# Cross-attention phase: early activation-table warm-up on the Scalar engine and a new order for the residual accumulator loads on the Sync queue

A Trainium2 kernel in raw Bass, reviewed for correctness before it was run.

## The reference

~~~python
import numpy as np
import jax
import jax.numpy as jnp
def _softmax(x, axis=-1):
    return jax.nn.softmax(x, axis=axis)
def _gelu(x):
    return jax.nn.gelu(x, approximate=True)
def _silu(x):
    return jax.nn.silu(x)
def _sigmoid(x):
    return jax.nn.sigmoid(x)
def _layernorm(x, axis=-1, eps=1e-05):
    m = jnp.mean(x, axis=axis, keepdims=True)
    v = jnp.var(x, axis=axis, keepdims=True)
    return (x - m) / jnp.sqrt(v + eps)
def _scatter_add(tgt, idx, src, axis=0):
    return tgt.at[idx].add(src)
def _segment_sum(src, seg, n):
    return jax.ops.segment_sum(src, seg, n)
kernel_name = 'mk_decoder_preln_d1_seqx_r4_86ef7a'
def setup_inputs(seed: int=0):
    np.random.seed(seed)
    _w = jnp.asarray
    def _rec_inputs():
        import jax
        import jax.numpy as jnp
        _rk = jax.random.key(seed)
        x = 7.22e-05 + 1 * jax.random.normal(jax.random.fold_in(_rk, 1), (16, 128, 1024), jnp.float32)
        _lenS = 128 - jax.random.randint(jax.random.fold_in(_rk, 7), (16,), 0, max(1, 128 // 4) + 1, jnp.int32)
        _lenS2 = 128 - jax.random.randint(jax.random.fold_in(_rk, 8), (16,), 0, max(1, 128 // 4) + 1, jnp.int32)
        _ctx_4096P = jax.random.normal(jax.random.fold_in(_rk, 11), (16, 16, 1024), jnp.float32)
        _ctx_4096c = jax.random.dirichlet(jax.random.fold_in(_rk, 511), 0.3 * jnp.ones((16,), jnp.float32), (16, 128))
        _ctx_4096t = jnp.einsum('bsk,bkd->bsd', _ctx_4096c, _ctx_4096P)
        _ctx_4096t = _ctx_4096t * jax.lax.rsqrt(jnp.mean(jnp.square(_ctx_4096t)) + 1e-12) * 0.953939
        ctx_4096 = 4.13588e-05 + 0.999923 * (_ctx_4096t + 0.3 * jax.random.normal(jax.random.fold_in(_rk, 611), (16, 128, 1024), jnp.float32))
        return (x, ctx_4096)
    x, ctx_4096 = _rec_inputs()
    def _L0_attn_setup():
        import jax, jax.numpy as jnp
        import numpy as np
        SEQ, BATCH, HIDDEN = (512, 1, 1024)
        NUM_HEADS, NUM_KV_HEADS, HEAD_DIM = (32, 8, 128)
        Q_PER_GROUP = NUM_HEADS // NUM_KV_HEADS
        TOTAL_PROJ = NUM_KV_HEADS * (Q_PER_GROUP + 2) * HEAD_DIM
        key = jax.random.key(seed)
        k1, k2, k3 = jax.random.split(key, 3)
        tokens = jax.random.normal(k1, (SEQ, BATCH, HIDDEN), dtype=jnp.float32)
        weight_qkv = jax.random.normal(k2, (TOTAL_PROJ, HIDDEN), dtype=jnp.float32) * (2.0 / (TOTAL_PROJ + HIDDEN)) ** 0.5
        weight_proj = jax.random.normal(k3, (HIDDEN, NUM_HEADS * HEAD_DIM), dtype=jnp.float32) * (2.0 / (HIDDEN + NUM_HEADS * HEAD_DIM)) ** 0.5
        return {'tokens': tokens, 'weight_qkv': weight_qkv, 'weight_proj': weight_proj}
    _L0_attn_all = _L0_attn_setup()
    _L0_attn_in = {k: v for k, v in _L0_attn_all.items() if k in ('weight_qkv', 'weight_proj')}
    del _L0_attn_all
    def _L0_xattn_setup():
        import jax, jax.numpy as jnp
        import numpy as np
        import math
        D_MODEL = 256
        NHEAD = 16
        MAX_SUP = 4
        DK = D_MODEL // NHEAD
        DM = D_MODEL * MAX_SUP
        B, S = (2, 256)
        key = jax.random.key(seed)
        ks = jax.random.split(key, 12)
        std = 0.02
        inp = {'q': jax.random.normal(ks[0], (B, S, DM), jnp.float32), 'k': jax.random.normal(ks[1], (B, S, DM), jnp.float32), 'v': jax.random.normal(ks[2], (B, S, DM), jnp.float32), 'Wq': jax.random.normal(ks[3], (DM, DM), jnp.float32) * std, 'bq': jnp.zeros((DM,), jnp.float32), 'Wk': jax.random.normal(ks[4], (DM, DM), jnp.float32) * std, 'bk': jnp.zeros((DM,), jnp.float32), 'Wv': jax.random.normal(ks[5], (DM, DM), jnp.float32) * std, 'bv': jnp.zeros((DM,), jnp.float32), 'interference': jax.random.normal(ks[6], (NHEAD, MAX_SUP, MAX_SUP), jnp.float32), 'amp': jnp.ones((1,), jnp.float32), 'Wo': jax.random.normal(ks[7], (DM, DM), jnp.float32) * std, 'bo': jnp.zeros((DM,), jnp.float32)}
        return inp
    _L0_xattn_all = _L0_xattn_setup()
    _L0_xattn_in = {k: v for k, v in _L0_xattn_all.items() if k in ('Wq', 'bq', 'Wk', 'bk', 'Wv', 'bv', 'interference', 'amp', 'Wo', 'bo')}
    del _L0_xattn_all
    def _L0_ffn_setup():
        import jax, jax.numpy as jnp
        import numpy as np
        IN, OUT = (1024, 1024)
        R_TOP, R_INT = (64, 4)
        R_TAIL = min(IN, OUT) - R_TOP
        B, S = (4, 256)
        key = jax.random.key(seed)
        ks = jax.random.split(key, 10)
        sc = 1.0 / np.sqrt(OUT)
        x = jax.random.normal(ks[0], (B, S, IN), jnp.float32)
        U_top = jax.random.normal(ks[1], (OUT, R_TOP), jnp.float32) * sc
        Vh_top = jax.random.normal(ks[2], (R_TOP, IN), jnp.float32) * sc
        U_tail = jax.random.normal(ks[3], (OUT, R_TAIL), jnp.float32) * sc
        Vh_tail = jax.random.normal(ks[4], (R_TAIL, IN), jnp.float32) * sc
        S_top = jnp.sort(jax.random.uniform(ks[5], (R_TOP,), jnp.float32, 1.0, 10.0))[::-1]
        S_tail = jnp.sort(jax.random.uniform(ks[6], (R_TAIL,), jnp.float32, 0.01, 1.0))[::-1]
        U_tail_r = U_tail[:, :R_INT]
        S_tail_r = S_tail[:R_INT]
        Vh_tail_r = Vh_tail[:R_INT, :]
        alpha = jnp.ones((R_TOP,), jnp.float32)
        beta = jnp.zeros((R_TOP,), jnp.float32)
        D = jnp.ones((R_INT,), jnp.float32)
        R = jnp.eye(R_INT, dtype=jnp.float32) + 0.01 * jax.random.normal(ks[7], (R_INT, R_INT), jnp.float32)
        bias = jax.random.normal(ks[8], (OUT,), jnp.float32) * 0.02
        return dict(x=x, U_top=U_top, S_top=S_top, Vh_top=Vh_top, U_tail=U_tail, S_tail=S_tail, Vh_tail=Vh_tail, U_tail_r=U_tail_r, S_tail_r=S_tail_r, Vh_tail_r=Vh_tail_r, alpha=alpha, beta=beta, D=D, R=R, bias=bias)
    _L0_ffn_all = _L0_ffn_setup()
    _L0_ffn_in = {k: v for k, v in _L0_ffn_all.items() if k in ('U_top', 'S_top', 'Vh_top', 'U_tail', 'S_tail', 'Vh_tail', 'U_tail_r', 'S_tail_r', 'Vh_tail_r', 'alpha', 'beta', 'D', 'R', 'bias')}
    del _L0_ffn_all
    return {'x': x, 'ctx_4096': ctx_4096, 'L0_attn_weight_qkv': _L0_attn_in['weight_qkv'], 'L0_attn_weight_proj': _L0_attn_in['weight_proj'], 'L0_xattn_Wq': _L0_xattn_in['Wq'], 'L0_xattn_bq': _L0_xattn_in['bq'], 'L0_xattn_Wk': _L0_xattn_in['Wk'], 'L0_xattn_bk': _L0_xattn_in['bk'], 'L0_xattn_Wv': _L0_xattn_in['Wv'], 'L0_xattn_bv': _L0_xattn_in['bv'], 'L0_xattn_interference': _L0_xattn_in['interference'], 'L0_xattn_amp': _L0_xattn_in['amp'], 'L0_xattn_Wo': _L0_xattn_in['Wo'], 'L0_xattn_bo': _L0_xattn_in['bo'], 'L0_ffn_U_top': _L0_ffn_in['U_top'], 'L0_ffn_S_top': _L0_ffn_in['S_top'], 'L0_ffn_Vh_top': _L0_ffn_in['Vh_top'], 'L0_ffn_U_tail': _L0_ffn_in['U_tail'], 'L0_ffn_S_tail': _L0_ffn_in['S_tail'], 'L0_ffn_Vh_tail': _L0_ffn_in['Vh_tail'], 'L0_ffn_U_tail_r': _L0_ffn_in['U_tail_r'], 'L0_ffn_S_tail_r': _L0_ffn_in['S_tail_r'], 'L0_ffn_Vh_tail_r': _L0_ffn_in['Vh_tail_r'], 'L0_ffn_alpha': _L0_ffn_in['alpha'], 'L0_ffn_beta': _L0_ffn_in['beta'], 'L0_ffn_D': _L0_ffn_in['D'], 'L0_ffn_R': _L0_ffn_in['R'], 'L0_ffn_bias': _L0_ffn_in['bias']}
def reference(x, ctx_4096, L0_attn_weight_qkv, L0_attn_weight_proj, L0_xattn_Wq, L0_xattn_bq, L0_xattn_Wk, L0_xattn_bk, L0_xattn_Wv, L0_xattn_bv, L0_xattn_interference, L0_xattn_amp, L0_xattn_Wo, L0_xattn_bo, L0_ffn_U_top, L0_ffn_S_top, L0_ffn_Vh_top, L0_ffn_U_tail, L0_ffn_S_tail, L0_ffn_Vh_tail, L0_ffn_U_tail_r, L0_ffn_S_tail_r, L0_ffn_Vh_tail_r, L0_ffn_alpha, L0_ffn_beta, L0_ffn_D, L0_ffn_R, L0_ffn_bias):
    import jax
    import jax.numpy as jnp
    def _L0_attn_ref(tokens, weight_qkv, weight_proj):
        import jax, jax.numpy as jnp
        import numpy as np
        SEQ, BATCH, HIDDEN = (512, 1, 1024)
        NUM_HEADS, NUM_KV_HEADS, HEAD_DIM = (32, 8, 128)
        Q_PER_GROUP = NUM_HEADS // NUM_KV_HEADS
        TOTAL_PROJ = NUM_KV_HEADS * (Q_PER_GROUP + 2) * HEAD_DIM
        S, B, H = tokens.shape
        scale = 1.0 / HEAD_DIM ** 0.5
        qkv = jnp.einsum('sbh,ph->sbp', tokens, weight_qkv)
        qkv = qkv.reshape(S, B, NUM_KV_HEADS, Q_PER_GROUP + 2, HEAD_DIM)
        q = qkv[:, :, :, :Q_PER_GROUP, :].reshape(S, B, NUM_HEADS, HEAD_DIM)
        k = qkv[:, :, :, Q_PER_GROUP, :]
        v = qkv[:, :, :, Q_PER_GROUP + 1, :]
        k = jnp.repeat(k, Q_PER_GROUP, axis=2)
        v = jnp.repeat(v, Q_PER_GROUP, axis=2)
        q = q.transpose(1, 2, 0, 3)
        k = k.transpose(1, 2, 0, 3)
        v = v.transpose(1, 2, 0, 3)
        scores = jnp.einsum('bhsd,bhtd->bhst', q, k) * scale
        causal = jnp.tril(jnp.ones((S, S), dtype=bool))
        scores = jnp.where(causal, scores, jnp.finfo(scores.dtype).min)
        attn = jax.nn.softmax(scores, axis=-1)
        out = jnp.einsum('bhst,bhtd->bhsd', attn, v)
        out = out.transpose(2, 0, 1, 3).reshape(S, B, NUM_HEADS * HEAD_DIM)
        return jnp.einsum('sbe,he->sbh', out, weight_proj)
    def _L0_xattn_ref(q, k, v, Wq, bq, Wk, bk, Wv, bv, interference, amp, Wo, bo):
        import jax, jax.numpy as jnp
        import numpy as np
        import math
        D_MODEL = 256
        NHEAD = 16
        MAX_SUP = 4
        DK = D_MODEL // NHEAD
        DM = D_MODEL * MAX_SUP
        B, S = (2, 256)
        b, s, dm = q.shape
        H, M = (interference.shape[0], interference.shape[1])
        dk = dm // (H * M)
        def proj(x, W, bias):
            y = x @ W.T + bias
            y = y.reshape(b, s, H, dk, M)
            return jnp.transpose(y, (0, 2, 1, 3, 4))
        qh = proj(q, Wq, bq)
        kh = proj(k, Wk, bk)
        vh = proj(v, Wv, bv)
        def interfere(x):
            return x + 0.1 * amp[0] * jnp.einsum('bhsdi,hij->bhsdj', x, interference)
        qh, kh, vh = (interfere(qh), interfere(kh), interfere(vh))
        scores = jnp.einsum('bhqdm,bhkdm->bhqkm', qh, kh) / math.sqrt(dk)
        weights = jax.nn.softmax(scores, axis=3)
        out = jnp.einsum('bhqkm,bhkdm->bhqdm', weights, vh)
        out = jnp.transpose(out, (0, 2, 1, 3, 4)).reshape(b, s, dm)
        return out @ Wo.T + bo
    def _L0_ffn_ref(x, U_top, S_top, Vh_top, U_tail, S_tail, Vh_tail, U_tail_r, S_tail_r, Vh_tail_r, alpha, beta, D, R, bias):
        import jax, jax.numpy as jnp
        import numpy as np
        IN, OUT = (1024, 1024)
        R_TOP, R_INT = (64, 4)
        R_TAIL = min(IN, OUT) - R_TOP
        B, S = (4, 256)
        s_head = jax.nn.relu(S_top * alpha + beta)
        W_head = U_top * s_head[None, :] @ Vh_top
        W_tail = U_tail * S_tail[None, :] @ Vh_tail
        Bm = U_tail_r * S_tail_r[None, :]
        delta = Bm * jax.nn.relu(D)[None, :] @ R @ Vh_tail_r
        W_eff = W_head + W_tail + delta
        return jnp.einsum('bsi,oi->bso', x, W_eff) + bias
    x = x + _L0_attn_ref(_layernorm(x, axis=-1), L0_attn_weight_qkv, L0_attn_weight_proj)
    x = x + _L0_xattn_ref(_layernorm(x, axis=-1), ctx_4096, ctx_4096, L0_xattn_Wq, L0_xattn_bq, L0_xattn_Wk, L0_xattn_bk, L0_xattn_Wv, L0_xattn_bv, L0_xattn_interference, L0_xattn_amp, L0_xattn_Wo, L0_xattn_bo)
    x = x + _L0_ffn_ref(_layernorm(x, axis=-1), L0_ffn_U_top, L0_ffn_S_top, L0_ffn_Vh_top, L0_ffn_U_tail, L0_ffn_S_tail, L0_ffn_Vh_tail, L0_ffn_U_tail_r, L0_ffn_S_tail_r, L0_ffn_Vh_tail_r, L0_ffn_alpha, L0_ffn_beta, L0_ffn_D, L0_ffn_R, L0_ffn_bias)
    return x
_drawn_inputs = setup_inputs
def setup_inputs(seed=0):
    import zlib
    import numpy as np
    out = dict(_drawn_inputs(seed))
    spreads = {'L0_xattn_bq': (0.0, 0.8),
     'L0_xattn_bk': (0.0, 0.8),
     'L0_xattn_bv': (0.0, 0.1),
     'L0_xattn_bo': (0.0, 0.1),
     'L0_ffn_alpha': (1.0, 0.2),
     'L0_ffn_beta': (0.0, 0.644),
     'L0_ffn_D': (1.0, 0.6)}
    factors = {'L0_ffn_S_tail_r': 8.0, 'L0_ffn_bias': 6.322}
    for name, (base, spread) in spreads.items():
        noise = np.random.default_rng([zlib.crc32(name.encode()), seed]).standard_normal(out[name].shape)
        drawn = base * np.exp(spread * noise) if base else spread * noise
        out[name] = jnp.asarray(drawn.astype(out[name].dtype))
    for name, factor in factors.items():
        out[name] = (out[name] * factor).astype(out[name].dtype)
    return out
~~~

## The kernel before

This version passed the check below.

Parts that the change does not touch are left out, as marked.

~~~python
import numpy as np
import concourse.bass as bass
from concourse import mybir
from contextlib import ExitStack
F32 = mybir.dt.float32
F32R = mybir.dt.float32r
ALU = mybir.AluOpType
ACT = mybir.ActivationFunctionType
AX = mybir.AxisListType
P = 128
D = 1024
KC = D // P
HALF = 512
TOKENS = 2048
TILES = 4
BT = TILES * P
BLOCKS = TOKENS // BT
EPS = 1e-5
MASKED = -1e30
SEQ = 16
KVH = 8
QPG = 4
HD = 128
SELF_SCALE = 1.0 / HD ** 0.5
QW = 32
QUADS = P // QW
CH = D // P
SLOTS = 8
DK = 16
MS = 4
CROSS_SCALE = 1.0 / DK ** 0.5
R_TOP = 64
R_INT = 4
# ... lines 34 to 43 left out
class Constants:
    IDENT_READY = 4
    MASKS_READY = 8
    def __init__(self, nc, ctx, sems, ident, causal_t, coef, bias_qkv, eps, b_nat, inter_rows, inter_all, amp_col, s_sb, s_all, alpha, beta):
        def sb(name, shape):
            return ctx.enter_context(nc.sbuf_tensor(f"set_{name}", shape, F32))
        def sem(name):
            return sems.enter_context(nc.semaphore(f"set_{name}"))
        self.nc, self.ident, self.causal_t, self.coef = nc, ident, causal_t, coef
        self.bias_qkv, self.eps = bias_qkv, eps
        self.b_nat, self.inter_rows, self.inter_all, self.amp_col = b_nat, inter_rows, inter_all, amp_col
        self.s_sb, self.s_all, self.alpha, self.beta = s_sb, s_all, alpha, beta
# ... lines 56 to 96 left out
    def epsilon(self, dve):
        self.nc.vector.memset(self.eps[:], EPS).then_inc(self.steps, 1)
    def mixers(self, dve):
        nc, steps, coef, mix = self.nc, self.steps, self.coef, self.mix
        dve.wait_ge(self.masks_built, self.MASKS_READY)
        nc.vector.tensor_reduce(self.same_m[:], self.ident[:].rearrange("p (k j) -> p j k", j=MS), AX.X,
                                ALU.add).then_inc(steps, 1)
        for q in range(QUADS):
            rows = slice(q * QW, (q + 1) * QW)
            nc.vector.tensor_copy(self.causal_t[rows], self.causal[rows, rows])
        dve.wait_ge(self.small_loaded, 112)
        nc.vector.tensor_scalar(self.amp01[:], self.amp[:], 0.1, None, ALU.mult).then_inc(steps, 1)
        nc.vector.memset(self.same_i[:], 0.0).then_inc(steps, 1)
        dve.wait_ge(steps, 4)
        for c in range(CH):
            ins = nc.vector.scalar_tensor_tensor(self.mix_rows[:, c], self.inter[:, c], self.amp01[:], self.same_m[:],
                                                 ALU.mult, ALU.add)
        ins.then_inc(steps, 1)
        for i in range(MS):
            ins = nc.vector.memset(self.same_i[:, :, i, :, i], 1.0)
        ins.then_inc(steps, 1)
        dve.wait_ge(steps, 6)
        nc.vector.scalar_tensor_tensor(coef[:].rearrange("p c i h j -> p (c i h j)"),
                                       coef[:].rearrange("p c i h j -> p (c i h j)"), self.amp01[:],
                                       self.same_i[:].rearrange("p c i h j -> p (c i h j)"), ALU.mult, ALU.add
                                       ).then_inc(steps, 1)
        hd = self.same_hd[:].rearrange("p (h d) -> p h d", h=2)
        mv = mix[:].rearrange("p c (h j d) -> p c h j d", h=2, j=MS)
        for c in range(CH):
            for h in range(2):
                ins = nc.vector.tensor_tensor(
                    mv[:, c, h], hd[:, h].unsqueeze(1).broadcast_to([P, MS, DK]),
                    self.mix_rows[:, c].unsqueeze(2).broadcast_to([P, MS, DK]), ALU.mult)
        ins.then_inc(steps, 1)
        top = self.s_sb[0:R_TOP, 0:1]
        nc.vector.tensor_scalar(top, top, self.ab[:, 0:1], self.ab[:, 1:2], ALU.mult, ALU.add).then_inc(steps, 1)
        dve.wait_ge(steps, 9)
        nc.vector.tensor_scalar(top, top, 0.0, None, ALU.max).then_inc(steps, 1)
    COEF_READY = 7
    MIX_READY = 8
    def bias(self, pe, bias_ps):
        pe.wait_ge(self.steps, self.MIX_READY)
        pe.wait_ge(self.small_loaded, 112)
        for c in range(CH):
            ins = self.nc.tensor.matmul(bias_ps[:, c * 3:c * 3 + 3], self.mix[:, c], self.bias_raw[:, c],
                                        start=True, stop=True)
        ins.then_inc(self.bias_mixed, 1)
    def take_bias(self, dve, bias_ps, s_masked):
        dve.wait_ge(self.bias_mixed, 1)
        self.nc.vector.tensor_copy(self.bias_qkv[:].rearrange("p c w -> p (c w)"), bias_ps[:, 0:CH * 3]
                                   ).then_inc(s_masked, 1)
class NormBuffers:
    GROUPS = 2 * TILES
    def __init__(self, nc, ctx, sems, tag, eps, offset=None, halves=None):
        self.nc, self.eps, self.offset = nc, eps, offset
        def sb(name, shape, dt=F32):
            return ctx.enter_context(nc.sbuf_tensor(f"{tag}_{name}", shape, dt))
        def sem(name):
            return sems.enter_context(nc.semaphore(f"{tag}_{name}"))
        self.x = sb("x", [P, TILES, D])
        self.stats = sb("stats", [P, TILES, 12])
        self.mv = sb("mv", [P, TILES, 2])
        self.std = sb("std", [P, TILES])
        self.idle = sb("idle", [P, 1])
        self.rstd = sb("rstd", [P, TILES])
        self.xh, self.xl = halves or (sb("xh", [P, KC, BT], F32R), sb("xl", [P, KC, BT], F32R))
        self.loaded = [sem(f"x_loaded{t}") for t in range(TILES)]
        self.offset_added = sem("offset_added") if offset is not None else None
        self.stats_done = sem("stats_done")
        self.moments_done = sem("moments_done")
        self.std_done = sem("std_done")
        self.rstd_done = sem("rstd_done")
        self.normal = sem("normal")
        self.turned = sem("turned")
        self.hi_done = sem("hi_done")
        self.lo_done = sem("lo_done")
    def moments(self, dve, b, tiles=range(TILES)):
        nc = self.nc
        for t in tiles:
            dve.wait_ge(self.loaded[t], b * 16 + 16)
            if self.offset is not None:
                nc.vector.tensor_tensor(self.x[:, t], self.x[:, t], self.offset[:], ALU.add
                                        ).then_inc(self.offset_added, 1)
                dve.wait_ge(self.offset_added, b * TILES + (t + 1))
            nc.vector.bn_stats(self.stats[:, t, 0:6], self.x[:, t, 0:HALF])
            nc.vector.bn_stats(self.stats[:, t, 6:12], self.x[:, t, HALF:D]).then_inc(self.stats_done, 1)
            dve.wait_ge(self.stats_done, b * TILES + (t + 1))
            nc.vector.memset(self.idle[:], 0.0)
            nc.vector.bn_aggr(self.mv[:, t], self.stats[:, t]).then_inc(self.moments_done, 1)
    def deviations(self, act, b):
        act.wait_ge(self.moments_done, b * TILES + TILES)
        self.nc.scalar.activation(self.std[:], self.mv[:, :, 1], ACT.Sqrt, bias=self.eps[:]
                                  ).then_inc(self.std_done, 1)
    def normalise(self, dve, b):
        nc = self.nc
        dve.wait_ge(self.std_done, b + 1)
        nc.vector.reciprocal(self.rstd[:], self.std[:]).then_inc(self.rstd_done, 1)
        dve.wait_ge(self.rstd_done, b + 1)
        for t in range(TILES):
            nc.vector.tensor_scalar(self.x[:, t], self.x[:, t], self.mv[:, t, 0:1], self.rstd[:, t:t + 1],
                                    ALU.subtract, ALU.mult).then_inc(self.normal, 1)
    def turn(self, pe, b, r, ident, bank):
        t, half = r // 2, r % 2
        pe.wait_ge(self.normal, b * TILES + (t + 1))
        for k in range(4):
            ins = self.nc.tensor.transpose(bank[:, k * P:(k + 1) * P],
                                           self.x[:, t, (4 * half + k) * P:(4 * half + k + 1) * P], ident[:])
        ins.then_inc(self.turned, 1)
    def part(self, a, r):
        t, half = r // 2, r % 2
        return a[:, 4 * half:4 * half + 4, t * P:(t + 1) * P]
    def high(self, act, b, r, bank):
        act.wait_ge(self.turned, b * self.GROUPS + (r + 1))
        self.nc.scalar.activation(self.part(self.xh, r), bank[:].rearrange("p (k n) -> p k n", k=4), ACT.Copy
                                  ).then_inc(self.hi_done, 1)
    def low(self, dve, b, r, bank):
        dve.wait_ge(self.hi_done, b * self.GROUPS + (r + 1))
        self.nc.vector.tensor_tensor(self.part(self.xl, r), bank[:].rearrange("p (k n) -> p k n", k=4),
                                     f32(self.part(self.xh, r)), ALU.subtract).then_inc(self.lo_done, 1)
class Step:
    def __init__(self, b, g, par, proj=True, attn=True, nxt=True, next_g=None, cross=False, norm=False,
                 steady=True):
        self.b, self.g, self.par = b, g, par
        self.n = b * 8 + g
        self.m = self.n + (-1)
        self.proj, self.attn = proj, attn
        self.nxt = nxt
        self.next_g = g + 1 if next_g is None else next_g
        self.cross = cross
        self.norm = norm
        self.steady = steady
        self.splits = attn and not steady
        self.attn_g = 7 if cross else g + (-1)
        self.attn_b = b + (-1) if cross else b
def unrolled(first_block, step):
    first_block()
    step(Step(0, 0, 0, attn=False, steady=False))
    for b in range(BLOCKS):
        last = b == BLOCKS - 1
        for g in range(1, 7):
            step(Step(b, g, g % 2, steady=not last))
        if not last:
            step(Step(b, 7, 1, next_g=0, norm=True))
            step(Step(b + 1, 0, 0, cross=True))
    step(Step(BLOCKS - 1, 7, 1, nxt=False, steady=False))
    step(Step(BLOCKS - 1, 8, 0, proj=False, nxt=False, steady=False))
def self_attention_phase(nc, sems, ident, causal_t, coef, bias_qkv, eps, small_inputs, x_rows, wqkv, wproj, w_turned, w_folded_hi, w_folded_lo, x1,
                         s_sb, factors, factors_hi, factors_lo, halves, wh, wl, ctxT, next_w_loaded):
    U = 2 + QPG
    PR = TILES * 2
    with ExitStack() as ctx:
        def sb(name, shape, dt=F32):
            return ctx.enter_context(nc.sbuf_tensor(name, shape, dt))
        def bank(name):
            return ctx.enter_context(nc.psum_tensor(name, [P, HALF], F32))
        def sem(name):
            return sems.enter_context(nc.semaphore(name))
        ln = NormBuffers(nc, ctx, sems, "sa_ln", eps)
        acc = sb("sa_acc", [P, TILES, D])
        wraw = sb("sa_wraw", [P, 3, D])
# ... lines 257 to 263 left out
        BLK = TILES * QPG
# ... lines 265 to 276 left out
        mixed = f32(foldl[:])
        consts = Constants(nc, ctx, sems, ident, causal_t, coef, bias_qkv, eps, **small_inputs)
        u_ps = [bank(f"sa_u{i}") for i in range(2)]
        pr_ps = [bank(f"sa_pr{i}") for i in range(2)]
# ... lines 281 to 300 left out
        TURNED, TOPPED, SUMMED, INVERTED, SCALED = range(1, 6)
# ... lines 302 to 315 left out
        HEAD_MIXES = 2 * MS - 1
        MIXES = 2 * HEAD_MIXES
        FOLDS = 3 * CH
# ... lines 319 to 328 left out
        def _(sp):
# ... lines 330 to 332 left out
            def load_x(b):
                for t in range(TILES):
                    sp.dma_start(ln.x[:, t], tile_of(x_rows, b * TILES + t)).then_inc(ln.loaded[t], 16)
            def load_acc(b):
                for t in range(TILES):
                    sp.dma_start(acc[:, t], tile_of(x_rows, b * TILES + t)).then_inc(acc_loaded[t], 16)
# ... lines 339 to 354 left out
            def step(s):
# ... lines 356 to 390 left out
                if s.proj and not s.attn:
                    load_acc(0)
                if s.cross or not s.proj:
                    for t in range(TILES):
# ... lines 395 to 593 left out
        def _(act):
# ... lines 595 to 606 left out
            def step(s):
# ... lines 608 to 656 left out
                def exps():
                    if not s.attn:
                        return
                    act.wait_ge(s_shifted, m + 1)
                    nc.scalar.activation(probs[:], probs[:], ACT.Exp, scale=SELF_SCALE).then_inc(exp_done, 1)
                def high_o(q):
                    if not s.attn:
# ... lines 664 to 796 left out
def cross_attention_phase(nc, sems, ident, bias_qkv, eps, x1, ctxT, w_folded_hi, w_folded_lo, wo, k_parts, q_parts,
                          x2, x2_stored, context_halves, wh, wl, uf_hi, uf_lo, vf_hi, vf_lo, ahead_loaded,
                          w_loaded):
    PR = TILES * 2
    U = 3
    WHICH = [1, 0, 2]
    PAIRS = SLOTS // 2
    PC = P // PAIRS
    PARTS = 3
    KSTACK = 16 * PARTS * 2
    QSTACK = 16 * PARTS
    STEPS = [CrossStep(n) for n in range(BLOCKS * CH + 1)]
    TURNS = [0, 2, 4, 6, 1, 3, 5, 7]
    EARLY = 2
    DP = 32
    SH = SLOTS // 2
    VW = 2 * (DK + DP)
    with ExitStack() as ctx:
        def sb(name, shape, dt=F32):
            return ctx.enter_context(nc.sbuf_tensor(name, shape, dt))
        def psum(name, cols=HALF):
            return ctx.enter_context(nc.psum_tensor(name, [P, cols], F32))
        def sem(name):
            return sems.enter_context(nc.semaphore(name))
        ln = NormBuffers(nc, ctx, sems, "ca_ln", eps)
        acc = sb("ca_acc", [P, TILES, D])
        ch = [context_halves[0], sb("ca_ch", [P, KC, BT], F32R)]
# ... lines 824 to 877 left out
        inv_done = sem("ca_inv_done")
        o_hi = sem("ca_o_hi")
        o_split = sem("ca_o_split")
        pr_done = sem("ca_pr_done")
        x_free = sem("ca_x_free")
        x1_by_i = x1.rearrange("t p n -> (t p) n").rearrange("(j i) n -> i j n", i=SEQ)
        block = ctx.enter_context(nc.Block())
        first_banks = [x_ps[:], o_ps[:], s_ps[:, 0:HALF], s_ps[:, HALF:2 * HALF], t_ps[:, 0:HALF], t_ps[:, HALF:2 * HALF]]
        def unit_order(n, u):
            return u if n else [0, 2, 1][u]
        def pr_bank(t, half):
            return o_ps if (t, half) == (TILES - 1, 1) else x_ps
        def turn_bank(i, b):
            if b and i < EARLY:
                return o_ps[:]
            if b:
                return [x_ps, o_ps][i % 2][:]
            return first_banks[i % len(first_banks)]
        @block.sync
        def _(sp):
            def weights(u, g):
                first = CH * WHICH[u]
                sp.dma_start(f32(wh[:, u]), tile_of(w_folded_hi, g + first)).then_inc(w_loaded[u], 16)
                sp.dma_start(f32(wl[:, u]), tile_of(w_folded_lo, g + first)).then_inc(w_loaded[u], 16)
            def next_weights(s, u):
                if s.next:
                    sp.wait_ge(u_done, s.n * U + 1 + unit_order(s.n, u))
                    weights(u, s.next_g)
            def load(b, dst, sem_of_tile, ts):
                for t in ts:
                    sp.dma_start(dst[:, t], tile_of(x1_by_i, b * TILES + t)).then_inc(sem_of_tile[t], 16)
            def load_context(b, k):
                sp.wait_ge(c_split, b * KC + k)
                sp.dma_start(craw[:], tile_of(ctxT, b * KC + k)).then_inc(c_loaded, 16)
            def stack_keys(a, part):
                by_slot = part.rearrange("(r w d) n -> w d r n", w=2, d=DK)
                for w in range(2):
                    rows = slice(a * PC + w * DK, a * PC + (w + 1) * DK)
                    sp.dma_start(f32(kstack[rows, :, w]), by_slot[w]).then_inc(k_stacked, 16)
            def stack_queries(a, part):
                sp.dma_start(f32(qstack[a * PC:(a + 1) * PC]), part.rearrange("(r p) n -> p r n", p=PC)
                             ).then_inc(q_stacked, 16)
            def store_x2(s, t):
                sp.wait_ge(x_free, s.m * PR + (2 * t + 3))
                sp.dma_start(tile_of(x2, s.attn_b * TILES + t), acc[:, t]).then_inc(x2_stored[t], 16)
            def load_out(s):
                sp.wait_ge(ow_split, s.n + 1)
                sp.dma_start(owraw[:], tile_of(wo, s.g)).then_inc(owraw_loaded, 16)
            def load_acc(b, t):
                sp.wait_ge(x2_stored[t], b * 16)
                load(b, acc, acc_loaded, [t])
            load(0, ln.x, ln.loaded, range(TILES))
            for s in STEPS:
                after_closing = s.n > CH and s.g == 1
                if s.attn and s.proj:
                    next_weights(STEPS[s.m], 2)
                if after_closing:
                    store_x2(STEPS[s.m], TILES - 1)
                if s.more:
                    load_context(s.b + 1, s.g)
                if s.proj:
                    if s.attn:
                        load_out(s)
                    next_weights(s, 0)
                    sp.wait_ge(u_hi, s.n * 2 + 1)
                    sp.dma_start(k_parts[0], f32(kh[:])).then_inc(k_hi_stored, 16)
                    sp.wait_ge(u_free, s.n * U + 3)
                    sp.dma_start(k_parts[1], f32(kl[:])).then_inc(k_lo_stored, 16)
                    if after_closing:
                        load_acc(s.b, 1)
                        load_acc(s.b, 2)
                        load_acc(s.b, 3)
                    if s.attn:
                        sp.wait_ge(s_done, s.m * TILES + TILES)
                    else:
                        sp.wait_ge(cleared, 1)
                    sp.wait_ge(k_hi_stored, s.n * 16 + 16)
                    stack_keys(0, k_parts[0])
                    sp.wait_ge(u_hi, s.n * 2 + 2)
                    sp.dma_start(q_parts[0], f32(qh[:])).then_inc(q_hi_stored, 16)
                    stack_keys(2, k_parts[0])
                    sp.wait_ge(u_free, s.n * U + 3 + unit_order(s.n, 1))
                    sp.dma_start(q_parts[1], f32(ql[:])).then_inc(q_lo_stored, 16)
                    sp.wait_ge(k_lo_stored, s.n * 16 + 16)
                    stack_keys(1, k_parts[1])
                    sp.wait_ge(q_hi_stored, s.n * 16 + 16)
                    stack_queries(0, q_parts[0])
                    stack_queries(1, q_parts[0])
                    sp.wait_ge(q_lo_stored, s.n * 16 + 16)
                    stack_queries(2, q_parts[1])
                    if not s.attn:
                        load_out(s)
                        load(0, acc, acc_loaded, range(TILES))
                    next_weights(s, 1)
                if s.more and 1 <= s.g <= TILES:
                    sp.wait_ge(ln.turned, s.b * ln.GROUPS + ln.GROUPS)
                    load(s.b + 1, ln.x, ln.loaded, [s.g - 1])
                if s.b == BLOCKS - 1 and 1 <= s.g <= KC // 2:
                    for k in (2 * s.g - 2, 2 * s.g - 1):
                        for half, part in zip(context_halves, (vf_hi, vf_lo)):
                            sp.dma_start(f32(half[:, k]), part[k, :, 0:HALF]).then_inc(ahead_loaded, 16)
                if not s.proj:
                    sp.wait_ge(u_done, s.n * U)
                    for k in range(U):
                        sp.dma_start(f32(wh[:, k]), uf_hi[k]).then_inc(ahead_loaded, 16)
                        sp.dma_start(f32(wl[:, k]), uf_lo[k]).then_inc(ahead_loaded, 16)
                if s.closing:
                    if s.proj:
                        store_x2(s, 0)
                        store_x2(s, 1)
                        load_acc(s.b, 0)
                        store_x2(s, 2)
                    else:
                        for t in range(TILES):
                            store_x2(s, t)
        @block.gpsimd
        def _(pool):
            pool.sem_inc(ow_split, 1)
            pool.sem_inc(c_split, KC)
            nc.gpsimd.memset(f32(kstack[:]), 0.0).then_inc(cleared, 1)
            nc.gpsimd.memset(v[:], 0.0).then_inc(cleared, 1)
            def out_weights(s):
                if not s.attn:
                    return
                pool.wait_ge(ow_hi, s.m + 1)
                nc.gpsimd.tensor_tensor(owl[:], owraw[:], f32(owh[:]), ALU.subtract).then_inc(ow_split, 1)
            def context_low(b, k):
                pool.wait_ge(c_hi, b * KC + (k + 1))
                nc.gpsimd.tensor_tensor(cl[b % 2][:, k], craw[:], f32(ch[b % 2][:, k]), ALU.subtract
                                        ).then_inc(c_split, 1)
            def normal_probs(s, t):
                if not s.attn:
                    return
                for half in range(2):
                    pool.wait_ge(inv_done, (s.m * TILES + t) * 2 + (half + 1))
                    js = slice(half * SH, (half + 1) * SH)
                    nc.gpsimd.tensor_tensor(probs[:, t % 2, js], probs[:, t % 2, js],
                                            inv[:, t % 2, js].unsqueeze(2).broadcast_to([P, SH, P]), ALU.mult
                                            ).then_inc(probs_ready, 1)
            for s in STEPS:
                normal_probs(s, 0)
                out_weights(s)
# ... lines 1020 to 1181 left out
                project(3, 1)
            for s in STEPS:
                step(s)
        @block.scalar
        def _(act):
            act.sem_inc(probsT_ready, 1)
            act.sem_inc(exp_done, 2)
            act.sem_inc(c_hi, KC)
            def context_high(b, k):
                act.wait_ge(c_loaded, (b - 1) * 16 * KC + (16 * k + 16))
                nc.scalar.activation(ch[b % 2][:, k], craw[:], ACT.Copy).then_inc(c_hi, 1)
            def high_x(b, i):
                act.wait_ge(ln.turned, b * ln.GROUPS + (i + 1))
                nc.scalar.activation(ln.part(ln.xh, TURNS[i]), turn_bank(i, b).rearrange("p (k n) -> p k n", k=4),
                                     ACT.Copy).then_inc(ln.hi_done, 1)
            def step(s):
                n, m = s.n, s.m
                def high_unit(u, dst, hi_stored, lo_stored):
                    if not s.proj:
                        return
                    if s.attn:
                        act.wait_ge(hi_stored, n * 16)
                        act.wait_ge(lo_stored, n * 16)
                    act.wait_ge(u_done, n * U + 1 + unit_order(n, u))
                    w = WHICH[u]
                    nc.scalar.activation(dst[:], u_ps[(n * U + unit_order(n, u)) % 2][:], ACT.Identity,
                                         bias=bias_qkv[:, s.g, w:w + 1]).then_inc(u_hi, 1)
                def out_weights():
                    if not s.attn:
                        return
                    act.wait_ge(pr_done, m * PR + 1)
                    act.wait_ge(owraw_loaded, m * 16 + 16)
                    nc.scalar.activation(owh[:], owraw[:], ACT.Copy).then_inc(ow_hi, 1)
                def exps(t, *halves):
                    if not s.attn:
                        return
                    for half in halves:
                        if half == 0:
                            act.wait_ge(s_top, m * TILES + (t + 1))
                            nc.scalar.activation(negtop[:], top[:], ACT.Copy, scale=-CROSS_SCALE
                                                 ).then_inc(negtop_ready, 1)
                            act.wait_ge(negtop_ready, m * TILES + (t + 1))
                        for j in range(half * SH, (half + 1) * SH):
                            ins = nc.scalar.activation(probs[:, t % 2, j], s_ps[:, j * P:(j + 1) * P], ACT.Exp,
                                                       scale=CROSS_SCALE, bias=negtop[:, j:j + 1])
                        ins.then_inc(exp_done, 1)
                def copy_probs(t):
                    if not s.attn:
                        return
                    act.wait_ge(probs_turned, m * TILES + (t + 1))
                    nc.scalar.activation(probsT[:], t_ps[:], ACT.Copy).then_inc(probsT_ready, 1)
                def high_o(t):
                    if not s.attn:
                        return
                    act.wait_ge(pv_done, m * TILES + (t + 1))
                    nc.scalar.activation(oh[:, t % 2], o_ps[:, 0:P], ACT.Copy).then_inc(o_hi, 1)
                def high_now(*numbers):
                    for i in numbers if s.first else ():
                        high_x(s.b, i)
                def high_early(i):
                    if s.last:
                        high_x(s.b + 1, i)
                if not s.attn:
                    ln.deviations(act, 0)
                    high_unit(0, kh, k_hi_stored, k_lo_stored)
                    high_now(*range(ln.GROUPS))
                    high_unit(1, qh, q_hi_stored, q_lo_stored)
                    context_high(1, 0)
                    return
                out_weights()
                high_now(2)
                exps(0, 0)
                high_now(3)
                exps(0, 1)
                high_now(4, 5, 6)
                high_unit(0, kh, k_hi_stored, k_lo_stored)
                high_now(7)
                exps(1, 0)
                copy_probs(0)
                exps(1, 1)
                high_o(0)
                exps(2, 0, 1)
                copy_probs(1)
                high_o(1)
                exps(3, 0)
                high_unit(1, qh, q_hi_stored, q_lo_stored)
                exps(3, 1)
                high_early(0)
                copy_probs(2)
                high_o(2)
                high_early(1)
                copy_probs(3)
                high_o(3)
                if s.more:
                    context_high(s.b + 1, s.g)
                    if s.g == 5:
                        ln.deviations(act, s.b + 1)
            for s in STEPS:
                step(s)
        @block.vector
        def _(dve):
            dve.sem_inc(u_free, 2)
            dve.sem_inc(o_split, 1)
            dve.sem_inc(x_free, 1)
            def low_x(b, i):
                dve.wait_ge(ln.hi_done, b * ln.GROUPS + (i + 1))
                part = TURNS[i]
                nc.vector.tensor_tensor(ln.part(ln.xl, part), turn_bank(i, b).rearrange("p (k n) -> p k n", k=4),
                                        f32(ln.part(ln.xh, part)), ALU.subtract).then_inc(ln.lo_done, 1)
            def step(s):
                n, m = s.n, s.m
                def low_unit(u, dst, hi, number):
                    if not s.proj:
                        return
                    dve.wait_ge(u_hi, n * 2 + number)
                    w = WHICH[u]
                    nc.vector.scalar_tensor_tensor(dst[:], u_ps[(n * U + unit_order(n, u)) % 2][:],
                                                   bias_qkv[:, s.g, w:w + 1], f32(hi[:]),
                                                   ALU.add, ALU.subtract).then_inc(u_free, 1)
                def copy_vT():
                    if not s.proj:
                        return
                    dve.wait_ge(u_done, n * U + 1 + unit_order(n, 2))
                    nc.vector.tensor_scalar(vT[:], u_ps[(n * U + unit_order(n, 2)) % 2][:], bias_qkv[:, s.g, 2:3], None,
                                            ALU.add).then_inc(u_free, 1)
                def place_v():
                    if not s.attn:
                        return
# ... lines 1310 to 1435 left out
def ffn_phase(nc, sems, ident, eps, x2, x2_stored, halves, u_first, bo, v_hi, v_lo, u_hi, u_lo, ahead_loaded,
              u_rT, vh_r, s_r, d_r, r_mat, bias, out):
    STACK = 3 * 32
    with ExitStack() as ctx:
        def sb(name, shape, dt=F32):
            return ctx.enter_context(nc.sbuf_tensor(name, shape, dt))
        def sem(name):
            return sems.enter_context(nc.semaphore(name))
        AHEAD = 3
        bo_sb = sb("ff_bo", [P, D])
        ln = NormBuffers(nc, ctx, sems, "ff_ln", eps, offset=bo_sb, halves=halves)
        acc = sb("ff_acc", [P, TILES, D])
        uh_rest = sb("ff_uh", [P, KC - AHEAD, D], F32R)
# ... lines 1449 to 1458 left out
        banks = [ctx.enter_context(nc.psum_tensor(f"ff_ps{i}", [P, HALF], F32)) for i in range(8)]
# ... lines 1460 to 1483 left out
        STORED = 16 * BLOCKS
        DELTA_PARTS, SUMMED_BIASES = 3, 4
        NWE = 2 * KC
        YB = 2 * TILES
# ... lines 1488 to 1493 left out
        def _(sp):
# ... lines 1495 to 1511 left out
            for k in range(KC):
                sp.wait_ge(v_used, k + 1)
                sp.dma_start(f32(vh_sb[:, k]), v_hi[k, :, HALF:D]).then_inc(v_loaded[k // 2], 16)
                sp.dma_start(f32(vl_sb[:, k]), v_lo[k, :, HALF:D]).then_inc(v_loaded[k // 2], 16)
            def load_acc(b, t):
                sp.wait_ge(stored[t], b * 16 + STORED)
                sp.dma_start(acc[:, t], tile_of(x2, b * TILES + t)).then_inc(acc_loaded[t], 16)
# ... lines 1519 to 1521 left out
            with sp.Fori(0, BLOCKS - 1) as b:
                load_acc(b, 0)
                load_acc(b, 1)
                load_next_x(b, 0)
                load_next_x(b, 1)
                load_acc(b, 2)
                load_next_x(b, 2)
                load_next_x(b, 3)
                load_acc(b, 3)
            for t in range(TILES):
                load_acc(BLOCKS - 1, t)
        @block.tensor
        def _(pe):
# ... lines 1535 to 1696 left out
def decoder_layer(nc, a, out):
    x1 = nc.dram_tensor("x1", (TOKENS // P, P, D), F32, kind="Internal").ap()
    x2 = nc.dram_tensor("x2", (TOKENS // P, P, D), F32, kind="Internal").ap()
    w_folded_hi = nc.dram_tensor("w_folded_hi", (3 * CH, P, D), F32, kind="Internal").ap()
    w_folded_lo = nc.dram_tensor("w_folded_lo", (3 * CH, P, D), F32, kind="Internal").ap()
    k_parts = nc.dram_tensor("k_parts", (2, P, BT), F32, kind="Internal").ap()
    q_parts = nc.dram_tensor("q_parts", (2, P, BT), F32, kind="Internal").ap()
    u_hi, u_lo, v_hi, v_lo = [nc.dram_tensor(name, (KC, P, D), F32, kind="Internal").ap()
                              for name in ("u_hi", "u_lo", "v_hi", "v_lo")]
    with ExitStack() as sems, ExitStack() as ctx:
        def sb(name, shape, stack=ctx, dt=F32):
            return stack.enter_context(nc.sbuf_tensor(name, shape, dt))
        ident = sb("ident", [P, P])
        bias_qkv = sb("bias_qkv", [P, CH, 3])
        eps = sb("eps", [P, 1])
        halves = [sb(f"halves_{part}", [P, KC, BT], dt=F32R) for part in "hl"]
        wh, wl = [sb(f"three_w{part}", [P, 3, D], dt=F32R) for part in "hl"]
        next_w_loaded = [sems.enter_context(nc.semaphore(f"next_w_loaded{u}")) for u in range(3)]
        with ExitStack() as first_phases:
# ... lines 1716 to 1718 left out
            small_inputs = {"b_nat": a["b_nat"], "inter_rows": a["inter_rows"], "inter_all": a["inter_all"],
                            "amp_col": a["amp_col"], "s_sb": s_sb, "s_all": a["s_all"], "alpha": a["alpha"],
                            "beta": a["beta"]}
            self_attention_phase(nc, sems, ident, causal_t, coef, bias_qkv, eps, small_inputs, a["x_rows"], a["wqkv"], a["wproj"],
                                 a["w_turned"], w_folded_hi, w_folded_lo, x1, s_sb, (a["uT"], a["vh"]),
                                 (u_hi, v_hi), (u_lo, v_lo), halves, wh, wl, a["ctxT"], next_w_loaded)
        ahead_loaded = sems.enter_context(nc.semaphore("ahead_loaded"))
        x2_stored = [sems.enter_context(nc.semaphore(f"x2_stored{t}")) for t in range(TILES)]
        cross_attention_phase(nc, sems, ident, bias_qkv, eps, x1, a["ctxT"], w_folded_hi, w_folded_lo, a["wo"],
                              k_parts, q_parts, x2, x2_stored, halves, wh, wl, u_hi, u_lo, v_hi, v_lo, ahead_loaded,
                              next_w_loaded)
        ffn_phase(nc, sems, ident, eps, x2, x2_stored, halves, (wh, wl), a["bo"], v_hi, v_lo, u_hi, u_lo, ahead_loaded,
                  a["u_rT"], a["vh_r"], a["s_r"], a["d_r"], a["r_mat"], a["ffn_bias"], out)
def layouts(i):
# ... lines 1733 to 1763 left out
def kernel(**inputs):
# ... lines 1765 to 1768 left out
    aps = {name: nc.dram_tensor(f"in_{name}", a.shape, F32, kind="ExternalInput").ap()
           for name, a in given.items()}
    out = nc.dram_tensor("out_x", (TOKENS // P, P, D), F32, kind="ExternalOutput").ap()
# ... lines 1772 to 1775 left out
~~~

## The change

The change hides latency in the cross-attention phase. Two tiny activations on the eps column, one Sqrt and one Exp, pull each activation table in while the Scalar engine would otherwise wait, and they write to a two-column scratch tile that nothing reads. On the Sync queue, the three accumulator tiles reloaded after a block closes are spread out. Tile 1 goes earlier because it is needed first, tile 2 stays, and tile 3 moves behind the first key stacking so that it does not delay the key and query traffic.

~~~diff
--- before.py
+++ after.py
@@ -157,8 +157,9 @@
         self.stats = sb("stats", [P, TILES, 12])
         self.mv = sb("mv", [P, TILES, 2])
         self.std = sb("std", [P, TILES])
         self.idle = sb("idle", [P, 1])
+        self.table = sb("table", [P, 2])
         self.rstd = sb("rstd", [P, TILES])
         self.xh, self.xl = halves or (sb("xh", [P, KC, BT], F32R), sb("xl", [P, KC, BT], F32R))
         self.loaded = [sem(f"x_loaded{t}") for t in range(TILES)]
         self.offset_added = sem("offset_added") if offset is not None else None
@@ -182,8 +183,10 @@
             nc.vector.bn_stats(self.stats[:, t, 6:12], self.x[:, t, HALF:D]).then_inc(self.stats_done, 1)
             dve.wait_ge(self.stats_done, b * TILES + (t + 1))
             nc.vector.memset(self.idle[:], 0.0)
             nc.vector.bn_aggr(self.mv[:, t], self.stats[:, t]).then_inc(self.moments_done, 1)
+    def prepare(self, act, function, i):
+        self.nc.scalar.activation(self.table[:, i:i + 1], self.eps[:], function)
     def deviations(self, act, b):
         act.wait_ge(self.moments_done, b * TILES + TILES)
         self.nc.scalar.activation(self.std[:], self.mv[:, :, 1], ACT.Sqrt, bias=self.eps[:]
                                   ).then_inc(self.std_done, 1)
@@ -937,23 +940,25 @@
                     load_context(s.b + 1, s.g)
                 if s.proj:
                     if s.attn:
                         load_out(s)
+                    if after_closing:
+                        load_acc(s.b, 1)
                     next_weights(s, 0)
                     sp.wait_ge(u_hi, s.n * 2 + 1)
                     sp.dma_start(k_parts[0], f32(kh[:])).then_inc(k_hi_stored, 16)
                     sp.wait_ge(u_free, s.n * U + 3)
                     sp.dma_start(k_parts[1], f32(kl[:])).then_inc(k_lo_stored, 16)
                     if after_closing:
-                        load_acc(s.b, 1)
                         load_acc(s.b, 2)
-                        load_acc(s.b, 3)
                     if s.attn:
                         sp.wait_ge(s_done, s.m * TILES + TILES)
                     else:
                         sp.wait_ge(cleared, 1)
                     sp.wait_ge(k_hi_stored, s.n * 16 + 16)
                     stack_keys(0, k_parts[0])
+                    if after_closing:
+                        load_acc(s.b, 3)
                     sp.wait_ge(u_hi, s.n * 2 + 2)
                     sp.dma_start(q_parts[0], f32(qh[:])).then_inc(q_hi_stored, 16)
                     stack_keys(2, k_parts[0])
                     sp.wait_ge(u_free, s.n * U + 3 + unit_order(s.n, 1))
@@ -1241,9 +1246,11 @@
                 def high_early(i):
                     if s.last:
                         high_x(s.b + 1, i)
                 if not s.attn:
+                    ln.prepare(act, ACT.Sqrt, 0)
                     ln.deviations(act, 0)
+                    ln.prepare(act, ACT.Exp, 1)
                     high_unit(0, kh, k_hi_stored, k_lo_stored)
                     high_now(*range(ln.GROUPS))
                     high_unit(1, qh, q_hi_stored, q_lo_stored)
                     context_high(1, 0)
~~~

## The check

The check is the build for the chip, then a run in the instruction-level simulator with its race detector on. The run must end, and the outputs must be finite and agree with the reference within bounds. The ways it can end:

A. it passes
B. a data race: two accesses to the same memory (SBUF, PSUM or DRAM) that nothing orders, a PSUM bank conflict among them
C. a semaphore race: a wait that different increments can meet, or an increment or clear that is not ordered with a wait and can change what the wait sees
D. deadlock or hang: instructions wait on each other for ever, whether the build finds the cycle, the simulator stops, or the run times out
E. NaN or inf turns up in an output or on the way
F. wrong values: finite, but they differ from the reference by more than the check allows
G. a read of memory that was never written or still holds another tile's data, or an access out of bounds
H. the build refuses the kernel: no space, an operand or instruction that the hardware rules do not allow, or a check of the builder such as low-precision accumulation
I. the chip stops the program with an error

## The review, before the run

**Reordered `load_acc` calls, the main risk.** `after_closing` holds at n = 9, 17 and 25, taking CrossStep (not shown) to split n into block and chunk.

At n = 9, m = 8 and s.b = 1. Each load waits `sp.wait_ge(x2_stored[t], b * 16)`, that is 16. Stores of tiles 0 to 2 are issued in the closing part of step 8, and tile 3 at the top of step 9 by `store_x2(STEPS[s.m], TILES - 1)`. All three loads still follow their stores in the Sync queue, so no wait depends on a later instruction of that queue.

**Overwrite of `acc[t]`.** The store waits `x_free` at `s.m * PR + (2 * t + 3)`. With the initial increment of 1, this is the count after the second half of tile t is added: for m = 7, t = 3, 56 + 9 = 65 = 1 + 56 + 8. The load then waits for the store to complete. The new positions change none of this.

**Deadlock by the later tile 3.** This load now stands behind `sp.wait_ge(s_done, s.m * TILES + TILES)`, which is 36 at n = 9, and behind `k_hi_stored`.
- `s_done` at 36 needs the scores of tile 3 for m = 8.
- Adding into `acc[3]` needs project(3), which needs the value product, the exps and so the scores of tile 3. The add is downstream of the wait, so no cycle forms.
- Adds of tiles 1 and 2 may gate the shared `x_ps` bank before scores(3). Both loads are still issued before the `s_done` wait.
- `k_hi_stored` comes from a DMA already issued in the same step.
- The place of least trust is the Vector add, which is not shown. If it waited for all four `acc_loaded` semaphores before tile 0, a load standing behind a wait that needs that add would hang. The semaphores are per tile, and tile 0 is loaded in the closing step apart from the others. Both point to a wait per tile.

**Earlier tile 1.** It waits only for a store issued in step 8. Standing before `next_weights(s, 0)`, it can delay a weight load slightly but cannot block it.

**Semaphore counts.** Each `acc_loaded[t]` still gets one increment of 16 per block, and each `x2_stored[t]` likewise. No semaphore is added, and the load and store of one tile never overlap.

**`prepare` inputs.** `eps` is written by the Vector memset in the self-attention phase. The phase boundary orders it; the unguarded `nc.gpsimd.memset(f32(kstack[:]), 0.0)` at the start of the phase already relies on that boundary. Sqrt(1e-5) and exp(1e-5) are finite.

**`prepare` outputs.** The two calls write columns 0 and 1, disjoint bytes, once each, since `if not s.attn` is only step 0. Nothing reads `table`. Later Scalar instructions in the same in-order queue carry increments, so reuse of the bytes in the FFN phase is covered. The scratch tile lies near the end of the old self-attention x buffer, whose readers have finished by then.

**Operand form.** The calls use the default bias. `nc.scalar.activation(probs[:], probs[:], ACT.Exp, scale=SELF_SCALE)` already builds with it. A [P, 1] fp32 output in SBUF is legal. The Trainium skill's ScalarE activation page says the back end inserts a table load wherever one is needed, so changing the order of functions cannot give wrong values.

**Space and shift.** Eight bytes per partition, plus any padding, are added in all three phases. Cross-attention holds many 16 KiB buffers and is crowded, but its sizes are mostly in steps of kilobytes, so failure by a few bytes is unlikely. The shift comes before `acc` in every phase, so `acc` and later buffers keep their offsets relative to one another across phases. That preserves the aliasing of the final in-flight x2 stores with the FFN buffers.

**Numerics.** No arithmetic feeding an output changes.

Chances: A 91, B 2, C 1, D 3, E 0.3, F 0.7, G 0.5, H 1.3, I 0.2.
Forecast: A.

## The result

The version passed the check.

## An earlier try

An earlier version of this change failed with a data race:

~~~text
RaceCondition: Single-core race (core 0)
WRITE(ca_ln_table) without proper synchronization with prior op WRITE(ca_ln_table) which is Activation instruction #789, but this WRITE is only synchronized with Activation instructions through #788.
Prior Instruction I-25191 : ACT Activation out=[dt.float32@ca_ln_table_set:[[1, 128], [1, 1]]] in=[dt.float32@eps_set:[[1, 128], [1, 1]], 0, 1, 0] func=ActivationFunctionType.Sqrt 
Current Instruction I-25194 : ACT Activation out=[dt.float32@ca_ln_table_set:[[1, 128], [1, 1]]] in=[dt.float32@eps_set:[[1, 128], [1, 1]], 0, 1, 0] func=ActivationFunctionType.Exp 
~~~

From that version to this one:

~~~diff
--- before.py
+++ after.py
@@ -152,19 +152,19 @@
         def sb(name, shape, dt=F32):
             return ctx.enter_context(nc.sbuf_tensor(f"{tag}_{name}", shape, dt))
         def sem(name):
             return sems.enter_context(nc.semaphore(f"{tag}_{name}"))
         self.x = sb("x", [P, TILES, D])
         self.stats = sb("stats", [P, TILES, 12])
         self.mv = sb("mv", [P, TILES, 2])
         self.std = sb("std", [P, TILES])
         self.idle = sb("idle", [P, 1])
-        self.table = sb("table", [P, 1])
+        self.table = sb("table", [P, 2])
         self.rstd = sb("rstd", [P, TILES])
         self.xh, self.xl = halves or (sb("xh", [P, KC, BT], F32R), sb("xl", [P, KC, BT], F32R))
         self.loaded = [sem(f"x_loaded{t}") for t in range(TILES)]
         self.offset_added = sem("offset_added") if offset is not None else None
         self.stats_done = sem("stats_done")
         self.moments_done = sem("moments_done")
         self.std_done = sem("std_done")
         self.rstd_done = sem("rstd_done")
         self.normal = sem("normal")
@@ -178,20 +178,20 @@
             if self.offset is not None:
                 nc.vector.tensor_tensor(self.x[:, t], self.x[:, t], self.offset[:], ALU.add
                                         ).then_inc(self.offset_added, 1)
                 dve.wait_ge(self.offset_added, b * TILES + (t + 1))
             nc.vector.bn_stats(self.stats[:, t, 0:6], self.x[:, t, 0:HALF])
             nc.vector.bn_stats(self.stats[:, t, 6:12], self.x[:, t, HALF:D]).then_inc(self.stats_done, 1)
             dve.wait_ge(self.stats_done, b * TILES + (t + 1))
             nc.vector.memset(self.idle[:], 0.0)
             nc.vector.bn_aggr(self.mv[:, t], self.stats[:, t]).then_inc(self.moments_done, 1)
-    def prepare(self, act, function):
-        self.nc.scalar.activation(self.table[:], self.eps[:], function)
+    def prepare(self, act, function, i):
+        self.nc.scalar.activation(self.table[:, i:i + 1], self.eps[:], function)
     def deviations(self, act, b):
         act.wait_ge(self.moments_done, b * TILES + TILES)
         self.nc.scalar.activation(self.std[:], self.mv[:, :, 1], ACT.Sqrt, bias=self.eps[:]
                                   ).then_inc(self.std_done, 1)
     def normalise(self, dve, b):
         nc = self.nc
         dve.wait_ge(self.std_done, b + 1)
         nc.vector.reciprocal(self.rstd[:], self.std[:]).then_inc(self.rstd_done, 1)
         dve.wait_ge(self.rstd_done, b + 1)
@@ -1241,21 +1241,21 @@
                     act.wait_ge(pv_done, m * TILES + (t + 1))
                     nc.scalar.activation(oh[:, t % 2], o_ps[:, 0:P], ACT.Copy).then_inc(o_hi, 1)
                 def high_now(*numbers):
                     for i in numbers if s.first else ():
                         high_x(s.b, i)
                 def high_early(i):
                     if s.last:
                         high_x(s.b + 1, i)
                 if not s.attn:
-                    ln.prepare(act, ACT.Sqrt)
+                    ln.prepare(act, ACT.Sqrt, 0)
                     ln.deviations(act, 0)
-                    ln.prepare(act, ACT.Exp)
+                    ln.prepare(act, ACT.Exp, 1)
                     high_unit(0, kh, k_hi_stored, k_lo_stored)
                     high_now(*range(ln.GROUPS))
                     high_unit(1, qh, q_hi_stored, q_lo_stored)
                     context_high(1, 0)
                     return
                 out_weights()
                 high_now(2)
                 exps(0, 0)
                 high_now(3)
~~~

## Which parts matter

Each of these was run through the same check:

- the change without its part at lines 941 to 941 (from `next_weights(s, 0)`) of the kernel before: deadlocked ("DeadlockException: Deadlock detected! / simulate(): machine quiescent with 27 timeline(s) still parked — deadlock: /   core 0 I-16324: parked on SemWait { wait: SyncWait { sync_type: semaphore, id: 188, ant_name: Some("ca_u_done"), wait_mode: sem_ge_imm, wait_value: Some(30), wait_reg: None }, receive_overhead_ns: 0 }")

## Why

The version holds because two edits keep their counts and bytes apart: the reordered accumulator loads, and the two scratch activations.

**The scratch tile.** `prepare` issues activations with no `then_inc` and no wait. Between its two calls stands only `ln.deviations(act, 0)`, which waits on `moments_done`, a Vector semaphore. Nothing makes Scalar wait for the completion of its own Sqrt.

The earlier try decides this place. With `table` at `[P, 1]` both calls wrote the same bytes. The detector reported the Exp write as "only synchronized with Activation instructions through #788", while the Sqrt was #789. Both instructions are on ACT, so order within one engine did not count as order between two writes.

Here `self.table = sb("table", [P, 2])` and `self.table[:, i:i + 1]` give each call its own column. The calls stand under `if not s.attn`, which by the review's reading is step 0 only, so each column is written once. The slip would be to pass the same `i` twice: that is the earlier try's race.

**The read of `eps`.** `epsilon` writes it on Vector in the phase before, and `prepare` waits for nothing in its own phase. The earlier try already contained this read, and its report names the second write, not the read. That report also prints the operands after `eps` as `0, 1, 0`, so the default bias did not bring in another tensor.

**The reload of `acc`.** By the review's count, `after_closing` holds at n = 9, 17 and 25. Taking n = 9, with s.b = 1 and m = 8:
- In Sync's order, step 8 issues `store_x2` of tiles 0 and 1, `load_acc(s.b, 0)`, then `store_x2` of tile 2. Step 9 issues `store_x2(STEPS[s.m], TILES - 1)` near its top.
- `load_acc` of tile 1 now follows `load_out(s)`, tile 2 stays behind the `k_parts[1]` store, and tile 3 follows `stack_keys(0, k_parts[0])`.
- Each load waits `sp.wait_ge(x2_stored[t], b * 16)`, here 16, for a store issued earlier in the same queue. The overwrite of `acc[t]` is ordered by that wait wherever the load stands.

**Tile 3 behind `s_done`.** Its load now stands after `sp.wait_ge(s_done, s.m * TILES + TILES)`, which is 36 at n = 9. This would be a cycle if the scores needed the add of tile 3. The pass shows that they do not. Tile 1 placed behind the same wait is not run.

**The left-out part.** Without the new lines before `next_weights(s, 0)`, the old `load_acc(s.b, 1)` is still removed, so tile 1 is never reloaded. The simulator parked on `ca_u_done` at 30. In code order, two printed waits compute 30:
- Vector's `copy_vT` in step 9: 9 * 3 + 1 + 2.
- Sync's `next_weights(STEPS[s.m], 2)` at the top of step 10, after the place in step 9 where the load is missing.

Going by the names, the holder is the Tensor work that finishes the third unit of step 9, whose code is left out. The likely chain is that the Vector add of tile 1 waits for its load, a result bank is not freed, and the Tensor queue stops before that unit.

**Not settled.** The message names no engine, and those adds are not printed. The run shows that dropping the load deadlocks; it does not show that tile 1 must be early, since the kernel before passed with the load further down. No run separates tile 3's move from the rest, and no timing is shown.

## On a chip

The pass says nothing about the gain: the Trainium skill's ScalarE activation page puts a switch between the exp and sqrt sets at about 2.7 µs and says that the compiler's back end places the loads, and no run above shows where they fell. Whether the new order of loads shortens any wait on a chip is shown by nothing above.

## The review in hindsight

The forecast was right. Two steps decided it. The review matched each `load_acc` with an earlier `store_x2` in the same Sync queue at n = 9, with the real values 16 and 65. It also noted that `prepare` writes "columns 0 and 1, disjoint bytes, once each", which is exactly the difference from the earlier try that raced.

It named the Vector add as the place of least trust and said why per-tile semaphores make a hang unlikely. The left-out-part run ended in a deadlock, so the reloads were a fair place to spend the effort.

One statement rests on less than it claims, and one passage leaves something unsaid. "The scratch tile lies near the end of the old self-attention x buffer" depends on allocations that are not printed, and nothing above checks it. The passage on `prepare` outputs also speaks of the "same in-order queue". It does not say that queue order alone would not have cleared two writes to one column, although the earlier try shows that the detector refuses exactly that.

## What to carry to other kernels

A scratch output that nobody reads is still a write: in raw code, two writes to the same bytes on one engine were reported as a race because no wait between them covered the first (the wait on `moments_done` did not), so check that each has its own bytes or that a wait between them covers the completion of the first. When a load moves within a queue, check that it still follows the store it waits for, and that no wait now ahead of it needs its data. Check also that moving did not become dropping: the run with the reload removed deadlocked on a semaphore, `ca_u_done`, that the load does not itself increment.
